# A change to a kernel

A Trainium2 kernel in raw Bass. Each change is traced through the code before it is run; then its result is given, and at the end why.

## The inputs

From the reference program:

~~~python
kernel_name = 'mk_pixart_resid_d1_seqx_r4_e6dc56'
~~~

The reference program's inputs, by name, type and shape:

~~~text
x: float32 [4, 512, 256]
cond_1024: float32 [4, 256]
ctx_1024: float32 [4, 512, 256]
mask_BxS_bf0: bool [4, 512]
mask_BxS2_bf0: bool [4, 512]
L0_xcond_n1_w: float32 [6, 512, 256]
L0_xcond_n1_b: float32 [6, 512]
L0_xcond_n2_w: float32 [6, 512, 256]
L0_xcond_n2_b: float32 [6, 512]
L0_xcond_n3_w: float32 [6, 512, 256]
L0_xcond_n3_b: float32 [6, 512]
L0_xcond_qkv_w: float32 [6, 768, 256]
L0_xcond_so_w: float32 [6, 256, 256]
L0_xcond_cq_w: float32 [6, 256, 256]
L0_xcond_ck_w: float32 [6, 256, 256]
L0_xcond_cv_w: float32 [6, 256, 256]
L0_xcond_co_w: float32 [6, 256, 256]
L0_xcond_f1_w: float32 [6, 1024, 256]
L0_xcond_f1_b: float32 [6, 1024]
L0_xcond_f2_w: float32 [6, 256, 1024]
L0_xcond_f2_b: float32 [6, 256]
L0_ffn_router_w: float32 [256, 8]
L0_ffn_router_b: float32 [8]
L0_ffn_w1: float32 [8, 256, 512]
L0_ffn_b1: float32 [8, 512]
L0_ffn_w2: float32 [8, 512, 256]
L0_ffn_b2: float32 [8, 256]
~~~

## The kernel

This version passes the check below. Parts that the changes do not touch are left out, as marked.

~~~python
from contextlib import ExitStack
import numpy as np
import concourse.bass as bass
from concourse import mybir
F32, BF16, U8, U32 = mybir.dt.float32, mybir.dt.bfloat16, mybir.dt.uint8, mybir.dt.uint32
ALU, ACT, AX = mybir.AluOpType, mybir.ActivationFunctionType, mybir.AxisListType.X
NL, D, H, DFF, HD = 6, 256, 16, 1024, 16
B, S = 4, 512
T = B * S
NE, FE, CAP = 8, 512, 640
P = 128
# ... lines 12 to 19 stand in the diff
CHUNK_PLACES = {
    "HV": [1, 3], "T1": [4, 5, 6, 7], "HT": [5, 6], "HQ": [7, 8], "HK": [10, 11],
    "T2": [11, 12], "O": [13, 14], "LT": [19, 20],
}
# ... lines 24 to 47 left out
class Place:
    def __init__(self):
        self.layer = 0
    def at(self, count, per_layer):
# ... lines 52 to 56 left out
def run_slots(eng, place, head0, slot):
# ... lines 58 to 67 left out
    slot(2 * NJ, p2=True, p1=False, tail=True, head=False)
    slot(2 * NJ + 1, p2=False, p1=False, tail=True, head=False)
def build(nc, a, out):
    with ExitStack() as top:
        sb = lambda name, shape, dt=F32: top.enter_context(nc.sbuf_tensor(name, shape, dt))
        x = sb("x", [P, NT, D])
        mod = sb("mod", [P, 3 * NL, 4, B])
        ident = sb("ident", [P, P])
# ... lines 76 to 84 stand in the diff
        sem = lambda name: ctx.enter_context(nc.semaphore(name))
        NN = 3 * NL
        NG = -(-NN // 4)
        condT = sb("condT", [P, KD, 32])
        nw = sb("nw", [P, NN, KD, 2 * D])
        nb = sb("nb", [P, NN, 4])
        gb = sb("gb", [P, NG, 2 * D])
        mask8 = sb("mask8", [2 * B, S // 4], U32)
        st = sb("pst", [P, NT, 6])
        mv = sb("pmv", [P, NT, 2])
        lnv = sb("plnv", [P, NT])
        y0 = sb("py0", [P, NT])
        ve = sb("pve", [P, NT])
        t1 = sb("pt1", [P, NT])
        ps = ctx.enter_context(nc.psum_tensor("pps", [P, 8, 512], F32))
# ... lines 100 to 124 left out
        def _(pool):
            pool.memset(condT[:, :, :], 0.0).then_inc(s_condz, 1)
            pool.memset(ident[:, :], 0.0).then_inc(s_const, 1)
            pool.memset(identb[:, :], 0.0).then_inc(s_const, 1)
            pool.memset(eps[:, :], EPS).then_inc(s_const, 1)
# ... lines 130 to 134 left out
        def _(pe):
            pe.wait_ge(s_cond, 16)
            for g in range(NG):
                pe.wait_ge(s_nw[g], 16 * min(4, NN - 4 * g))
                for k in range(KD):
                    for j in range(4):
                        mm = nc.tensor.matmul(ps[32 * j:32 * j + 32, g, :], condT[:, k, :], nw[:, min(4 * g + j, NN - 1), k, :],
                                              start=(k == 0), stop=(k == KD - 1))
                mm.then_inc(s_gb, 1)
            pe.wait_ge(s_const, 5)
            for g in range(NG):
# ... lines 146 to 148 left out
                for m in range(4):
                    tr = nc.tensor.transpose(ps[:, 5 + g % 2, m * P:(m + 1) * P], gb[:, g, m * P:(m + 1) * P], ident[:, :])
                tr.then_inc(s_gbT, 1)
        @blk.scalar
        def _(act):
            act.preload_act_table_set(EXP_SET)
            for g in range(NG):
                act.wait_ge(s_gb, g + 1)
                nc.scalar.activation(gb[:, g, :], ps[:, g, :], ACT.Copy).then_inc(s_gbc, 1)
            act.wait_ge(s_const, 5)
            act.wait_ge(s_rs, 1)
            nc.scalar.activation(lnv[:, :], mv[:, :, 1], ACT.Ln, bias=eps[:, 0:1]).then_inc(s_rs, 1)
            act.wait_ge(s_rs, 2)
            nc.scalar.activation(y0[:, :], lnv[:, :], ACT.Exp, scale=-0.5).then_inc(s_rs, 1)
        @blk.vector
        def _(dve):
            n = [0]
            def link(ins):
                n[0] += 1
                ins.then_inc(s_d, 1)
                dve.wait_ge(s_d, n[0])
            dve.wait_ge(s_mask, 32)
            nc.vector.tensor_scalar(maskrow[:, :], mask8[:, :].bitcast(U8), MASKED, None, ALU.mult).then_inc(s_d, 1)
            n[0] += 1
            dve.wait_ge(s_x, 16)
            for t in range(NT):
                ins = nc.vector.bn_stats(st[:, t, :], x[:, t, :])
                ins.then_inc(s_d, 1)
            n[0] += NT
            dve.wait_ge(s_d, n[0])
            for t in range(NT):
                nc.vector.bn_aggr(mv[:, t, :], st[:, t, :]).then_inc(s_d, 1)
            n[0] += NT
            dve.wait_ge(s_d, n[0])
            nc.vector.tensor_scalar(ve[:, :], mv[:, :, 1], EPS, None, ALU.add).then_inc(s_rs, 1)
# ... lines 184 to 187 left out
            for t in range(NT):
                ins = nc.vector.tensor_scalar(x[:, t, :], x[:, t, :], mv[:, t, 0:1], y0[:, t:t + 1],
                                              ALU.subtract, ALU.mult)
                ins.then_inc(s_d, 1)
            n[0] += NT
            dve.wait_ge(s_nb, 16)
            for g in range(NG):
                dve.wait_ge(s_gbT, g + 1)
                w = min(4, NN - 4 * g)
                for m in range(4):
                    src = ps[:, 5 + g % 2, m * P:m * P + 32 * w].rearrange("p (j c) -> p j c", j=w)[:, :, 0:B]
                    ins = nc.vector.tensor_tensor(mod[:, 4 * g:4 * g + w, m, :], src,
                                                  nb[:, 4 * g:4 * g + w, m:m + 1].to_broadcast([P, w, B]), ALU.add)
                    if m == 3:
                        ins.then_inc(s_gbfree, 1)
                    else:
                        ins.then_inc(s_d, 1)
                        n[0] += 1
# ... lines 206 to 212 stand in the diff
        wself = sb("wself", [P, 4, KD, D])
        wcross = sb("wcross", [P, 4, KD, D])
        wf1 = sb("wf1", [P, KD, DFF])
        wf2 = sb("wf2", [P, FT, D])
        f1b = sb("f1b", [P, FT])
        f2b = sb("f2b", [P, D])
        qs = [sb(f"qstack{i}", [ROWS, H, S], BF16) for i in range(2)]
        ks = [sb(f"kstack{i}", [ROWS, H, S], BF16) for i in range(2)]
# ... lines 221 to 241 left out
        mv = sb("mv", [P, TT, 2])
        lnv = sb("lnv", [P, TT])
        y0 = sb("y0", [P, TT])
        ve = sb("ve", [P, TT])
        fence_at = sb("fence_at", [P, 1])
        bounce = [nc.dram_tensor(f"bounce{i}", (3, D, S), BF16, kind="Internal").ap() for i in range(2)]
# ... lines 248 to 335 left out
        def norms(place, k, what, add=0):
# ... lines 337 to 344 left out
        def _(sp):
# ... lines 346 to 353 left out
            def load_cross_ffn(k):
# ... lines 355 to 359 left out
                sp.dma_start(f2b[:, :], at_layer("f2b", k).to_broadcast([P, D])).then_inc(s_wffn, 16)
# ... lines 361 to 373 left out
            def load_stack(j, hf):
# ... lines 375 to 380 left out
                for w, (stack, order) in enumerate(((qs, Q_PARTS), (ks, K_PARTS))):
                    for r, part in enumerate(order):
                        sp.dma_start(stack[j % 2][HD * r:HD * (r + 1), heads, :],
                                     bounce[w][part].rearrange("(c h) n -> c h n", h=H)[:, heads, :]).then_inc(s_stack[hf], 16)
                row = j % NJ
                sp.dma_start(ks[j % 2][MASK_ROW:MASK_ROW + 1, heads, :],
                             maskrow[row:row + 1, None, :].to_broadcast([1, 8, S])).then_inc(s_stack[hf], 16)
# ... lines 388 to 395 left out
            def slot(k, p2, p1, tail, head):
# ... lines 397 to 400 left out
                if head and is_cross(k + 1):
                    wait_filled(sp, place, k, "HV", 1)
                    b = (k + 1) % B
                    sp.dma_start(ctxT[:, :, :], a["ctxT"].rearrange("(k p) n -> p k n", p=P)[:, :, b * S:(b + 1) * S]).then_inc(s_ctx, 16)
# ... lines 405 to 411 left out
                if head:
                    write_parts(k + 1)
                    load_stack(k + 1, 0)
                if p1:
# ... lines 416 to 421 stand in the diff
            place = Place()
            def stack_ones(i):
                pool.memset(qs[i][MASK_ROW:ROWS, :, :], 1.0).then_inc(s_init, 1)
                pool.memset(ks[i][MASK_ROW:ROWS, :, :], 1.0).then_inc(s_init, 1)
            stack_ones(0)
            pool.wait_ge(s_init, 2)
            def split(k, j, w):
# ... lines 429 to 433 left out
                nc.gpsimd.tensor_tensor(rot[:, 0, :], ropep[:, 0, :], ropep[:, 1, :], ALU.subtract).then_inc(s_rot, 1)
                nc.gpsimd.tensor_tensor(rot[:, 1, :], ropep[:, 2, :], ropep[:, 3, :], ALU.add).then_inc(s_rot, 1)
                pool.wait_ge(s_hi, done + 1)
                nc.gpsimd.tensor_tensor(rot[:, :, :], rot[:, :, :], parts[:, 0, :, :], ALU.subtract).then_inc(s_r1, 1)
                pool.wait_ge(s_mid, done + 1)
                nc.gpsimd.tensor_tensor(parts[:, 2, :, :], rot[:, :, :], parts[:, 1, :, :], ALU.subtract).then_inc(s_low, 1)
# ... lines 440 to 445 left out
            def slot(k, p2, p1, tail, head):
# ... lines 447 to 449 left out
                if tail and is_cross(k - 2):
                    j = k - 2
                    tiles = slice(TT * (j % B), TT * (j % B + 1))
                    pool.wait_ge(s_xnat, norms(place, k, "LT", 1))
                    pool.wait_ge(s_wffn, place.at(64 * (j // NJ + 1), 64))
                    nc.gpsimd.tensor_tensor(x[:, tiles, :], x[:, tiles, :], f2b[:, None, :].to_broadcast([P, TT, D]),
                                            ALU.add).then_inc(s_bias, 1)
            run_slots(pool, place, head0, slot)
        @blk.tensor
        def _(pe):
            place = Place()
            def begin(k, what, c):
                n = number[(k, what, c)]
                if n >= 2:
                    pe.wait_ge(s_read[n % 2], place.at(n // 2, CHUNKS_PER_LAYER // 2))
                return side[:, n % 2, :]
            def transposes(bank, tiles):
                for i, tile in enumerate(tiles):
                    tr = nc.tensor.transpose(bank[:, i * P:(i + 1) * P], tile, ident[:, :])
                tr.then_inc(s_full, 1)
            def project_T(bank, w, act_T, m):
                for k in range(KD):
                    mm = nc.tensor.matmul(bank, w[:, k, m * P:(m + 1) * P], act_T[:, k, :], start=(k == 0), stop=(k == KD - 1))
                mm.then_inc(s_full, 1)
            def project(bank, w, act_T, t0, nk):
                for i in range(2):
                    t = t0 + i
                    for k in range(nk):
                        mm = nc.tensor.matmul(bank[:, i * D:(i + 1) * D], act_T[:, k, t * P:(t + 1) * P], w[:, k, :],
                                              start=(k == 0), stop=(k == nk - 1))
                mm.then_inc(s_full, 1)
            def side_work(k, what, c):
# ... lines 482 to 515 left out
                elif what == "M":
                    j = k - 1 if c == 1 else k
                    pe.wait_ge(s_mpart, place.jobs(j, 2) + c + 1)
                    bank = begin(k, what, c)
                    for t in range(TT):
                        mm = nc.tensor.matmul(bank[0:16, t * P:(t + 1) * P], mpart[:, c, t, :, :].rearrange("p a b -> p (a b)"),
                                              identb[:, :], start=True, stop=True)
                    mm.then_inc(s_full, 1)
                elif what == "F1":
# ... lines 525 to 529 left out
                    bank = begin(k, what, c)
                    for i in range(2):
                        f = 2 * cc + i
                        for kk in range(KD):
                            mm = nc.tensor.matmul(bank[:, i * D:(i + 1) * D], wf1[:, kk, f * P:(f + 1) * P],
# ... lines 535 to 552 left out
            def pv(j, u):
# ... lines 554 to 557 left out
                for i in range(4):
                    h = 4 * g + i
                    mm = nc.tensor.matmul(psv[32 * i:32 * i + 32, 0, :], v[j % B][:, kt, (HD + 1) * h:(HD + 1) * h + 32],
# ... lines 561 to 593 left out
        def _(act):
            place = Place()
            act.preload_act_table_set(EXP_SET)
            def exp(j, u, i):
# ... lines 598 to 601 left out
                nc.scalar.activation(prob[:, 4 * (u % 2) + i, :], ps2[:, slot_of(j, n, RING2), :], ACT.Exp,
                                     scale=HD ** -0.5).then_inc(s_prob, 1)
# ... lines 604 to 637 left out
            def side_work(k, what, c):
                if what in ("HT", "LT"):
                    modulate(k, what, c)
                elif what == "T2":
                    wait_filled(act, place, k, what, c)
                    bank, read = bank_of(k, what, c)
                    nc.scalar.activation(aT[:, c, :], bank, ACT.Copy).then_inc(read, 1)
                elif what == "HV":
                    wait_filled(act, place, k, what, c)
                    bank, read = bank_of(k, what, c)
# ... lines 648 to 650 left out
                elif what == "M":
                    j = k - 1 if c == 1 else k
                    wait_filled(act, place, k, what, c)
                    bank, read = bank_of(k, what, c)
# ... lines 655 to 657 left out
                elif what == "F1":
                    wait_filled(act, place, k, what, c)
                    bank, read = bank_of(k, what, c)
                    for i in range(2):
                        f = 2 * (c % 4) + i
                        ins = nc.scalar.activation(hT[:, f, :], bank[:, i * D:(i + 1) * D], ACT.Gelu, bias=f1b[:, f:f + 1])
# ... lines 664 to 674 left out
            def slot(k, p2, p1, tail, head):
                plan = slot_chunks(k)
                ffn = tail and is_cross(k - 2)
                for u in range(SLOT_UNITS):
                    for i in range(4):
# ... lines 680 to 687 left out
                        at = 2 * u + CHUNK_STEPS.index(i)
# ... lines 689 to 704 left out
        def _(dve):
# ... lines 706 to 734 left out
            def normed(k, what, t):
                j = k - 2 if what == "LT" else k + 1
                ins = nc.vector.tensor_scalar(xnat[:, t, :], x[:, TT * (j % B) + t, :], mv[:, t, 0:1], y0[:, t:t + 1],
                                              ALU.subtract, ALU.mult)
                if t == TT - 1:
                    ins.then_inc(s_xnat, 1)
# ... lines 741 to 745 left out
            def shift_parts(j, hf):
                dve.wait_ge(s_p1free, place.jobs(j, 64) + 32 * (hf + 1))
                wait_step(step(nc.vector.tensor_copy(mpart[:, hf, :, 0, :], negmax[:, hf, :, :])))
                wait_step(step(nc.vector.tensor_tensor(mres[:, hf, :, :], negmax[:, hf, :, :], mpart[:, hf, :, 0, :], ALU.subtract)))
                nc.vector.tensor_copy(mpart[:, hf, :, 1, :], mres[:, hf, :, :]).then_inc(s_mpart, 1)
            def side_work(k, what, c):
# ... lines 752 to 754 left out
                bank, read = bank_of(k, what, c)
                if what == "T1":
                    heads = bank.rearrange("p (h e) -> p h e", h=H)
                    wait_step(step(nc.vector.reciprocal(recip[:, c, :], heads[:, :, HD])))
                    nc.vector.tensor_tensor(anat[:, c, :].rearrange("p (h d) -> p h d", h=H), heads[:, :, 0:HD],
                                            recip[:, c, :, None].to_broadcast([P, H, HD]), ALU.mult).then_inc(read, 1)
                elif what in ("HQ", "HK"):
# ... lines 762 to 767 left out
                    first, second = (cos, sin) if c == 0 else (sin, cos)
                    nc.vector.tensor_tensor(ropep[:, c, :], bank, first[:, :], ALU.mult)
                    nc.vector.tensor_tensor(ropep[:, 2 + c, :], bank, second[:, :], ALU.mult).then_inc(read, 1)
                else:
                    j = k - 2
                    t0 = TT * (j % B) + 2 * c
                    if what == "F2" and c == 0:
                        dve.wait_ge(s_bias, place.at(cross_before(j) + 1, B))
                    nc.vector.tensor_tensor(x[:, t0:t0 + 2, :], x[:, t0:t0 + 2, :], bank.rearrange("p (t d) -> p t d", t=2),
                                            ALU.add).then_inc(read, 1)
# ... lines 778 to 788 left out
            def slot(k, p2, p1, tail, head):
# ... lines 790 to 795 left out
                for u in range(SLOT_UNITS):
                    for i in range(TT):
# ... lines 798 to 801 left out
                        at = 4 * u + i
                        for what, wanted in (("HT", head), ("LT", ffn)):
# ... lines 804 to 812 left out
                            for t in range(TT):
                                if at == steps_of["tiles"][t]:
# ... lines 815 to 817 left out
                        at = 2 * u + CHUNK_STEPS.index(i)
                        for what, c in plan[at]:
                            side_work(k, what, c)
                if p1:
# ... lines 822 to 841 stand in the diff
        y0 = sb("ey0", [P, NT])
        ve = sb("eve", [P, NT])
        lg = sb("lg", [P, NT, NE])
        pr = sb("pr", [P, NT, NE])
        mx = sb("mx", [P, NT])
        top = sb("top", [P, NT, NE])
# ... lines 848 to 853 stand in the diff
        ones = sb("ones", [P, P], BF16)
# ... lines 855 to 868 stand in the diff
        s_z = sem("e_z")
        s_zTf = sem("e_zT_filled")
        s_zTr = sem("e_zT_read")
        s_logit = sem("e_logit")
        s_max = sem("e_max")
# ... lines 874 to 893 stand in the diff
            for i in range(NT // TT):
                tiles = slice(TT * i, TT * (i + 1))
# ... lines 896 to 917 stand in the diff
            pool.memset(upper[:, :], 1.0).then_inc(s_const, 1)
            pool.memset(base[:, 0, :], 0.0).then_inc(s_const, 1)
            for e in range(NE):
                pool.memset(lane[:, e:e + 1], float(e)).then_inc(s_const, 1)
# ... lines 922 to 927 stand in the diff
                tt, k = divmod(n, KD)
                pe.wait_ge(s_z, TT * tt + TT)
# ... lines 930 to 939 stand in the diff
                                          start=(k == 0), stop=(k == KD - 1))
            mm.then_inc(s_logit, 1)
            pe.wait_ge(s_pick, 1)
            pe.wait_ge(s_const, 4 + NE)
# ... lines 944 to 990 stand in the diff
            act.wait_ge(s_var, 1)
            nc.scalar.activation(lnv[:, :], mv[:, :, 1], ACT.Ln, bias=eps[:, 0:1]).then_inc(s_ln, 1)
            act.wait_ge(s_ln, 1)
            nc.scalar.activation(y0[:, :], lnv[:, :], ACT.Exp, scale=-0.5).then_inc(s_guess, 1)
            for n in range(NT // TT * KD):
                tt, k = divmod(n, KD)
                act.wait_ge(s_zTf, n + 1)
# ... lines 998 to 1021 stand in the diff
            def link(ins):
                steps[0] += 1
                ins.then_inc(s_d, 1)
                dve.wait_ge(s_d, steps[0])
            def each(make, n=NT):
                for t in range(n):
                    ins = make(t)
                    if t < n - 1:
                        steps[0] += 1
                        ins.then_inc(s_d, 1)
                link(ins)
# ... lines 1033 to 1039 stand in the diff
            dve.wait_ge(s_guess, 1)
            dve.wait_ge(s_var, 1)
            link(nc.vector.scalar_tensor_tensor(lnv[:, :], y0[:, :], -0.5, y0[:, :], ALU.mult, ALU.mult))
# ... lines 1043 to 1052 stand in the diff
            link(nc.vector.tensor_reduce(mx[:, :], lg[:, :, :], AX, ALU.max))
            nc.vector.tensor_tensor(lg[:, :, :], lg[:, :, :], wide(mx), ALU.subtract).then_inc(s_max, 1)
            dve.wait_ge(s_exp, 1)
            link(nc.vector.tensor_reduce(mx[:, :], pr[:, :, :], AX, ALU.add))
            link(nc.vector.reciprocal(lnv[:, :], mx[:, :]))
            link(nc.vector.tensor_tensor(pr[:, :, :], pr[:, :, :], wide(lnv), ALU.mult))
            each(lambda t: nc.vector.max(top[:, t, :], pr[:, t, :]))
            each(lambda t: nc.vector.max_index(idx[:, t, :], top[:, t, :], pr[:, t, :]))
            link(nc.vector.tensor_copy(idxf[:, :, :], idx[:, :, 0:2]))
            dve.wait_ge(s_const, 3 + NE)
            for i in range(2):
                link(nc.vector.tensor_tensor(pick[:, i, :, :], lane[:, None, :].to_broadcast([P, NT, NE]),
                                             idxf[:, :, i:i + 1].to_broadcast([P, NT, NE]), ALU.is_equal))
            nc.vector.tensor_tensor(pickb[:, :, :], pick[:, 0, :, :], pick[:, 1, :, :], ALU.add).then_inc(s_pick, 1)
# ... lines 1067 to 1113 stand in the diff
    g = {n: np.asarray(v) for n, v in inputs.items()}
    w = lambda n: g["L0_xcond_" + n]
    c = np.ascontiguousarray
    T_ = lambda m: m.transpose(0, 2, 1)
    order = np.arange(D).reshape(H, 2, HD // 2).transpose(1, 2, 0).reshape(-1)
    qkv = w("qkv_w")
    cos, sin = rope_tables()
    arrays = {
# ... lines 1122 to 1132 left out
        "f1b": c(w("f1_b").reshape(NL, FT, P).transpose(0, 2, 1)),
        "f2b": c(w("f2_b")),
        "cos": cos,
        "sin": sin,
        "rw": c(g["L0_ffn_router_w"]),
        "rb": c(g["L0_ffn_router_b"].reshape(1, NE)),
# ... lines 1139 to 1145 stand in the diff
    out = nc.dram_tensor("out", (T, D), F32, kind="ExternalOutput").ap()
    nc.disable_value_cache = True
    build(nc, aps, out)
    result = run_bass_kernel_spmd(nc, [{"in_" + n: v for n, v in arrays.items()}], core_ids=[0])
    return result.results[0]["out"].reshape(B, S, D)
~~~

## The check

Each version is built for the chip and then run in the instruction-level simulator with its race detector on. The run must end, and the outputs must be finite and agree with the reference within bounds. A version can fail by a data race, a semaphore race, a deadlock, NaN or inf, wrong values, a read of memory that it has not written, or a refusal by the build. The simulator fills memory that was never written with NaN and refuses most reads of bytes that still belong to an earlier tile. The race detector takes semaphore waits and drains, with what follows from them, as order. Queue order serves between TensorE's matmuls and transposes, except in the row-tile case below; on another engine it does not order a compute instruction's write after an earlier compute instruction's read, whatever the distance. It also counts as data races, when nothing orders them, two engines on one PSUM bank and 32-partition quadrant, reads included; two matmuls from different row tiles of one tiling mode into one bank and quadrant; and two Pool instructions in which different Q7 cores both read or both write the same 16 partitions, the cores being counted from each operand's start partition. A wait on an engine's compute instruction covers its earlier compute instructions. Most reads of SBUF or PSUM bytes last written under another tensor's name are refused, padding included.

## Change 1, to the kernel above

~~~diff
--- before.py
+++ after.py
@@ -12,8 +12,11 @@
 KD = D // P
 TT = S // P
 NT = T // P
+CT = CAP // P
 NJ = 2 * B
 EPS = 1e-5
+ROW = D + 4
+PAD_DMAS = NE + 1
 RING1 = 3
 RING2 = 2
 CHUNK_STEPS = (0, 2)
@@ -76,9 +79,12 @@
         identb = sb("identb", [P, P], BF16)
         eps = sb("eps", [P, 1])
         maskrow = sb("maskrow", [2 * B, S], BF16)
+        rows = nc.dram_tensor("expert_rows", (NE * CAP + T, ROW), F32, kind="Internal").ap()
+        acc = nc.dram_tensor("token_sums", (T + CAP, D), F32, kind="Internal").ap()
+        s_pad = top.enter_context(nc.semaphore("empty_rows_set"))
         prepare(nc, a, x, mod, ident, identb, eps, maskrow)
-        layers(nc, a, x, mod, ident, identb, eps, maskrow)
-        experts(nc, a, x, ident, eps, out)
+        layers(nc, a, x, mod, ident, identb, eps, maskrow, rows, acc, s_pad)
+        experts(nc, a, x, ident, eps, out, rows, acc, s_pad)
 def prepare(nc, a, x, mod, ident, identb, eps, maskrow):
     with ExitStack() as ctx:
         sb = lambda name, shape, dt=F32: ctx.enter_context(nc.sbuf_tensor(name, shape, dt))
@@ -206,7 +212,7 @@
             dve.wait_ge(s_gbfree, NG)
             dve.wait_ge(s_d, n[0])
             link(nc.vector.tensor_scalar(mod[:, :, 0:2, :], mod[:, :, 0:2, :], 1.0, None, ALU.add))
-def layers(nc, a, x, mod, ident, identb, eps, maskrow):
+def layers(nc, a, x, mod, ident, identb, eps, maskrow, rows, acc, s_pad):
     with ExitStack() as ctx:
         sb = lambda name, shape, dt=F32: ctx.enter_context(nc.sbuf_tensor(name, shape, dt))
         sem = lambda name: ctx.enter_context(nc.semaphore(name))
@@ -416,6 +422,11 @@
                     shift_rows(k, k, 0)
                 if head:
                     load_stack(k + 1, 1)
+                e = k - NJ - 2
+                if 0 <= e < NE:
+                    sp.dma_start(rows[e * CAP:(e + 1) * CAP, :], a["empty"]).then_inc(s_pad, 16)
+                if e == NE:
+                    sp.dma_start(acc[T:T + CAP, :], a["empty"][:, 0:D]).then_inc(s_pad, 16)
             run_slots(sp, place, head0, slot)
         @blk.gpsimd
         def _(pool):
@@ -822,20 +833,26 @@
                     shift_parts(k, 1)
             steps_at_loop = [0]
             run_slots(dve, place, head0, slot)
-def experts(nc, a, x, ident, eps, out):
+def experts(nc, a, x, ident, eps, out, rows, acc, s_pad):
     with ExitStack() as ctx:
         sb = lambda name, shape, dt=F32: ctx.enter_context(nc.sbuf_tensor(name, shape, dt))
         sem = lambda name: ctx.enter_context(nc.semaphore(name))
         xin = sb("xin", [P, NT, D])
-        z = sb("z", [P, NT, D])
+        zrow = sb("zrow", [P, NT, ROW])
         zT = sb("zT", [P, KD, T])
         rw = sb("rw", [P, KD, NE])
         rb = sb("rb", [P, NE])
-        b2 = sb("b2", [NE, D])
+        b2 = sb("b2", [P, NE, D])
         b1 = sb("b1", [P, NE, FE // P])
+        token = sb("token", [P, NT], U32)
         w1 = sb("w1", [P, 2, KD, FE])
         w2 = sb("w2", [P, 2, FE // P, D])
-        hg = sb("hg", [P, 2, FE // P, S])
+        xg = sb("xg", [P, 3, CT, ROW])
+        gT = sb("gT", [P, 2, KD, 3 * P])
+        hg = sb("hg", [P, 2, FE // P, 3 * P])
+        yb = sb("yb", [P, 2, CT, D])
+        gate = sb("gate", [P, NE, CT])
+        first = sb("first", [P, NE, CT])
         st = sb("est", [P, NT, 6])
         mv = sb("emv", [P, NT, 2])
         lnv = sb("elnv", [P, NT])
@@ -848,6 +865,7 @@
         idx = sb("idx", [P, NT, NE], U32)
         idxf = sb("idxf", [P, NT, 2])
         lane = sb("lane", [P, NE])
+        tokenf = sb("tokenf", [P, NT])
         pick = sb("pick", [P, 2, NT, NE])
         pickb = sb("pickb", [P, NT, NE], BF16)
         upper = sb("upper", [P, P], BF16)
@@ -855,14 +873,17 @@
         base = sb("base", [P, NT, NE])
         rank = sb("rank", [P, NT, NE])
         tot = sb("tot", [P, NT, NE])
-        we = sb("we", [P, NE, NT])
-        wT = sb("wT", [NE, T])
+        at = sb("at", [P, 2, NT])
+        kept = sb("kept", [P, 2, NT])
+        goal = sb("goal", [P, 2, NT])
+        goalu = sb("goalu", [P, 2, NT], U32)
         ps = ctx.enter_context(nc.psum_tensor("eps8", [P, 8, 512], F32))
         s_xin = [sem(f"e_xin{i}") for i in range(NT // TT)]
         s_small = sem("e_small")
         s_w = [sem(f"e_weights{i}") for i in range(2)]
         s_const = sem("e_const")
-        s_add = sem("e_sum")
+        s_sum = sem("e_sum")
+        s_acc = sem("e_acc_set")
         s_var = sem("e_var")
         s_ln = sem("e_ln")
         s_guess = sem("e_guess")
@@ -874,20 +895,24 @@
         s_exp = sem("e_exp")
         s_pick = sem("e_pick")
         s_count = sem("e_counts")
-        s_we = sem("e_gate")
-        s_wTf = sem("e_wT_filled")
-        s_wTr = sem("e_wT_read")
-        s_b2 = sem("e_b2")
-        s_b2r = sem("e_b2_read")
+        s_goal = sem("e_rows_chosen")
+        s_sent = sem("e_rows_sent")
+        s_xg = [sem(f"e_rows_loaded{i}") for i in range(3)]
+        s_gTf = sem("e_gT_filled")
+        s_gTr = sem("e_gT_read")
+        s_gate = sem("e_gate")
         s_hf = sem("e_h_filled")
         s_g = sem("e_gelu")
         s_yf = sem("e_y_filled")
         s_yr = sem("e_y_read")
+        s_yg = sem("e_y_gated")
+        s_add = sem("e_added")
         s_d = sem("e_dve")
         s_out = sem("e_out")
         FTE = FE // P
-        CH = T // S
         blk = ctx.enter_context(nc.Block())
+        PARTS = [(e, h) for e in range(NE) for h in range(2)]
+        tiles_of = lambda h: range(3) if h == 0 else range(3, CT)
         @blk.sync
         def _(sp):
             x_tiles = a["x"].rearrange("(t p) d -> p t d", p=P)
@@ -896,22 +921,34 @@
                 sp.dma_start(xin[:, tiles, :], x_tiles[:, tiles, :]).then_inc(s_xin[i], 16)
             sp.dma_start(rw[:, :, :], a["rw"].rearrange("(k p) e -> p k e", p=P)).then_inc(s_small, 16)
             sp.dma_start(rb[:, :], a["rb"].to_broadcast([P, NE])).then_inc(s_small, 16)
-            sp.dma_start(b2[:, :], a["b2"]).then_inc(s_small, 16)
+            sp.dma_start(token[:, :], a["token"]).then_inc(s_small, 16)
             sp.dma_start(b1[:, :, :], a["b1"]).then_inc(s_small, 16)
-            def load(e, i):
-                sp.dma_start(w1[:, i, :, :], e(a["w1"]).rearrange("e (k p) f -> p (e k) f", p=P)).then_inc(s_w[i], 16)
-                sp.dma_start(w2[:, i, :, :], e(a["w2"]).rearrange("e (k p) f -> p (e k) f", p=P)).then_inc(s_w[i], 16)
-            load(lambda ap: ap[0:1], 0)
-            load(lambda ap: ap[1:2], 1)
-            with sp.Fori(0, NE // 2 - 1) as pair:
-                for i in range(2):
-                    sp.wait_ge(s_yf, pair * (2 * 2 * CH) + (i + 1) * 2 * CH)
-                    load(lambda ap: ap[bass.ds(pair * 2 + (2 + i), 1)], i)
-            out_tiles = out.rearrange("(t p) d -> p t d", p=P)
-            for n in range(2 * CH):
-                sp.wait_ge(s_yr, (NE - 1) * 2 * CH + n + 1)
-                sp.dma_start(out_tiles[:, 2 * n:2 * n + 2, :], x[:, 2 * n:2 * n + 2, :]).then_inc(s_out, 16)
-            sp.wait_ge(s_out, 16 * 2 * CH)
+            sp.dma_start(b2[:, :, :].rearrange("p e d -> p (e d)"), a["b2"].to_broadcast([P, NE * D])).then_inc(s_small, 16)
+            def load_weights(e):
+                sp.dma_start(w1[:, e % 2, :, :], a["w1"][e].rearrange("(k p) f -> p k f", p=P)).then_inc(s_w[e % 2], 16)
+                sp.dma_start(w2[:, e % 2, :, :], a["w2"][e].rearrange("(k p) f -> p k f", p=P)).then_inc(s_w[e % 2], 16)
+            def load_rows(e):
+                sp.dma_start(xg[:, e % 3, :, :], rows[e * CAP:(e + 1) * CAP, :].rearrange("(j p) c -> p j c", p=P)).then_inc(s_xg[e % 3], 16)
+            for i in range(NT // TT):
+                tiles = slice(TT * i, TT * (i + 1))
+                sp.wait_ge(s_sum, i + 1)
+                sp.dma_start(acc[0:T, :].rearrange("(t p) d -> p t d", p=P)[:, tiles, :], x[:, tiles, :]).then_inc(s_acc, 16)
+            load_weights(0)
+            load_weights(1)
+            sp.wait_ge(s_sent, 16 * 2 * NT)
+            for e in range(3):
+                load_rows(e)
+            for e in range(2, NE):
+                sp.wait_ge(s_yf, 3 * (e - 2) + 3)
+                load_weights(e)
+                if e + 1 < NE:
+                    sp.wait_ge(s_add, 16 * CT * (e - 1))
+                    load_rows(e + 1)
+            sp.wait_ge(s_add, 16 * CT * NE)
+            for i in range(4):
+                part = slice(i * (T // 4), (i + 1) * (T // 4))
+                sp.dma_start(out[part, :].rearrange("(p t) d -> p (t d)", p=P), acc[part, :].rearrange("(p t) d -> p (t d)", p=P)).then_inc(s_out, 16)
+            sp.wait_ge(s_out, 16 * 4)
         @blk.gpsimd
         def _(pool):
             pool.memset(ones[:, :], 1.0).then_inc(s_const, 1)
@@ -922,6 +959,20 @@
             pool.wait_ge(s_const, 3 + NE)
             pool.affine_select(out=upper[:, :], in_=upper[:, :], compare_op=ALU.is_gt, fill=0.0, base=0,
                                pattern=[[1, P]], channel_multiplier=-1).then_inc(s_const, 1)
+            pool.wait_ge(s_pad, PAD_DMAS * 16)
+            pool.wait_ge(s_goal, 1)
+            for t in range(NT):
+                for i in range(2):
+                    pool.indirect_dma_start(rows, bass.IndirectOffsetOnAxis(goalu[:, i, t:t + 1], 0), zrow[:, t, :], None).then_inc(s_sent, 16)
+            pool.wait_ge(s_acc, 16 * (NT // TT))
+            for e in range(NE):
+                pool.wait_ge(s_xg[e % 3], 16 * (e // 3 + 1))
+                for j in range(CT):
+                    pool.wait_ge(s_yg, e * CT + j + 1)
+                    if j == 0 and e > 0:
+                        pool.wait_ge(s_add, 16 * CT * e)
+                    pool.indirect_dma_start(acc, bass.IndirectOffsetOnAxis(xg[:, e % 3, j, D:D + 1].bitcast(U32), 0), yb[:, e % 2, j, :], None,
+                                            compute_op=ALU.add).then_inc(s_add, 16)
         @blk.tensor
         def _(pe):
             for n in range(NT // TT * KD):
@@ -930,10 +981,10 @@
                 if n >= 2:
                     pe.wait_ge(s_zTr, n - 1)
                 for i in range(TT):
-                    tr = nc.tensor.transpose(ps[:, n % 2, i * P:(i + 1) * P], z[:, TT * tt + i, k * P:(k + 1) * P], ident[:, :])
+                    tr = nc.tensor.transpose(ps[:, n % 2, i * P:(i + 1) * P], zrow[:, TT * tt + i, k * P:(k + 1) * P], ident[:, :])
                 tr.then_inc(s_zTf, 1)
             pe.wait_ge(s_zTr, NT // TT * KD)
-            pe.wait_ge(s_small, 64)
+            pe.wait_ge(s_small, 80)
             for t in range(NT):
                 for k in range(KD):
                     mm = nc.tensor.matmul(ps[:, 2, t * NE:(t + 1) * NE], zT[:, k, t * P:(t + 1) * P], rw[:, k, :],
@@ -944,47 +995,53 @@
             picks = pickb[:, :, :].rearrange("p t e -> p (t e)")
             nc.tensor.matmul(ps[:, 3, 0:NT * NE], upper[:, :], picks, start=True, stop=True)
             nc.tensor.matmul(ps[:, 4, 0:NT * NE], ones[:, :], picks, start=True, stop=True).then_inc(s_count, 1)
-            pe.wait_ge(s_we, 1)
-            for t in range(NT):
-                tr = nc.tensor.transpose(ps[0:NE, 4 + t // 4, (t % 4) * P:(t % 4 + 1) * P], we[:, :, t], ident[:, :])
-            tr.then_inc(s_wTf, 1)
-            pe.wait_ge(s_wTr, 4)
-            for n in range(NT // 2):
-                if n >= 4:
-                    pe.wait_ge(s_b2r, n - 3)
-                for i in range(2):
-                    t = 2 * n + i
-                    mm = nc.tensor.matmul(ps[:, 4 + n % 4, i * D:(i + 1) * D], wT[:, t * P:(t + 1) * P], b2[:, :], start=True, stop=True)
-                mm.then_inc(s_b2, 1)
-            pe.wait_ge(s_b2r, NT // 2)
-            def pair(e0, first):
-                for i in range(2):
-                    for c in range(CH):
-                        n = i * CH + c
-                        chunk = e0 * CH + n
-                        if c == 0:
-                            pe.wait_ge(s_w[i], e0 * 16 + 32)
-                        for f in range(FTE):
-                            if not (first and n == 0):
-                                pe.wait_ge(s_g, chunk * FTE + (f + 1 - FTE))
-                            for k in range(KD):
-                                mm = nc.tensor.matmul(ps[:, f, :], w1[:, i, k, f * P:(f + 1) * P], zT[:, k, c * S:(c + 1) * S],
-                                                      start=(k == 0), stop=(k == KD - 1))
-                            mm.then_inc(s_hf, 1)
-                        for m in range(2):
-                            if not (first and n < 2):
-                                pe.wait_ge(s_yr, chunk * 2 + (m - 3))
-                            for q in range(2):
-                                for f in range(FTE):
-                                    if m == 0 and q == 0:
-                                        pe.wait_ge(s_g, chunk * FTE + (f + 1))
-                                    t = 2 * m + q
-                                    mm = nc.tensor.matmul(ps[:, 4 + 2 * (n % 2) + m, q * D:(q + 1) * D], hg[:, n % 2, f, t * P:(t + 1) * P],
-                                                          w2[:, i, f, :], start=(f == 0), stop=(f == FTE - 1))
-                            mm.then_inc(s_yf, 1)
-            pair(0, True)
-            with pe.Fori(1, NE // 2) as p:
-                pair(p * 2, False)
+            pe.wait_ge(s_goal, 1)
+            def gather_T(n):
+                e, h = PARTS[n]
+                if h == 0:
+                    pe.wait_ge(s_xg[e % 3], 16 * (e // 3 + 1))
+                for k in range(KD):
+                    if n:
+                        pe.wait_ge(s_gTr, KD * (n - 1) + k + 1)
+                    for i, j in enumerate(tiles_of(h)):
+                        tr = nc.tensor.transpose(ps[:, k, i * P:(i + 1) * P], xg[:, e % 3, j, k * P:(k + 1) * P], ident[:, :])
+                    tr.then_inc(s_gTf, 1)
+            def hidden(n):
+                e, h = PARTS[n]
+                cols = P * len(tiles_of(h))
+                pe.wait_ge(s_gTr, KD * (n + 1))
+                if h == 0:
+                    pe.wait_ge(s_w[e % 2], 32 * (e // 2 + 1))
+                for f in range(FTE):
+                    if n:
+                        pe.wait_ge(s_g, FTE * (n - 1) + f + 1)
+                    for k in range(KD):
+                        mm = nc.tensor.matmul(ps[:, 2 + f, 0:cols], w1[:, e % 2, k, f * P:(f + 1) * P], gT[:, n % 2, k, 0:cols],
+                                              start=(k == 0), stop=(k == KD - 1))
+                    mm.then_inc(s_hf, 1)
+            def outputs(n):
+                e, h = PARTS[n]
+                tiles = list(tiles_of(h))
+                for i, j in enumerate(tiles):
+                    m = 3 * e + j // 2 if h == 0 else 3 * e + 2
+                    bank = ps[:, 6 + m % 2, :]
+                    col = D * (i % 2)
+                    if col == 0 and m >= 2:
+                        pe.wait_ge(s_yr, m - 1)
+                    for f in range(FTE):
+                        if i == 0:
+                            pe.wait_ge(s_g, FTE * n + f + 1)
+                        mm = nc.tensor.matmul(bank[:, col:col + D], hg[:, n % 2, f, i * P:(i + 1) * P], w2[:, e % 2, f, :],
+                                              start=(f == 0), stop=(f == FTE - 1))
+                    if i % 2 == 1 or i == len(tiles) - 1:
+                        mm.then_inc(s_yf, 1)
+            gather_T(0)
+            hidden(0)
+            for n in range(len(PARTS)):
+                if n + 1 < len(PARTS):
+                    gather_T(n + 1)
+                    hidden(n + 1)
+                outputs(n)
         @blk.scalar
         def _(act):
             act.preload_act_table_set(EXP_SET)
@@ -998,24 +1055,25 @@
                 nc.scalar.activation(zT[:, k, tt * S:(tt + 1) * S], ps[:, n % 2, :], ACT.Copy).then_inc(s_zTr, 1)
             act.wait_ge(s_max, 1)
             nc.scalar.activation(pr[:, :, :], lg[:, :, :], ACT.Exp).then_inc(s_exp, 1)
-            act.wait_ge(s_wTf, 1)
-            for i in range(4):
-                nc.scalar.activation(wT[:, i * S:(i + 1) * S], ps[0:NE, 4 + i, :], ACT.Copy).then_inc(s_wTr, 1)
-            def pair(e0, first):
-                for i in range(2):
-                    for c in range(CH):
-                        n = i * CH + c
-                        chunk = e0 * CH + n
-                        for f in range(FTE):
-                            act.wait_ge(s_hf, chunk * FTE + (f + 1))
-                            if f == 0 and not (first and n < 2):
-                                act.wait_ge(s_yf, chunk * 2 - 2)
-                            bias = b1[:, i, f:f + 1] if first else \
-                                b1[:, bass.ds(e0 + i, 1), f:f + 1].rearrange("p a b -> p (a b)")
-                            nc.scalar.activation(hg[:, n % 2, f, :], ps[:, f, :], ACT.Gelu, bias=bias).then_inc(s_g, 1)
-            pair(0, True)
-            with act.Fori(1, NE // 2) as p:
-                pair(p * 2, False)
+            def gelu(n):
+                e, h = PARTS[n]
+                cols = P * len(tiles_of(h))
+                for f in range(FTE):
+                    act.wait_ge(s_hf, FTE * n + f + 1)
+                    if f == 0 and n >= 2:
+                        act.wait_ge(s_yf, 3 * (n // 2 - 1) + (2 if h == 0 else 3))
+                    nc.scalar.activation(hg[:, n % 2, f, 0:cols], ps[:, 2 + f, 0:cols], ACT.Gelu, bias=b1[:, e, f:f + 1]).then_inc(s_g, 1)
+            def gated(n):
+                e, h = PARTS[n]
+                act.wait_ge(s_gate, e + 1)
+                for j in tiles_of(h):
+                    act.wait_ge(s_yr, 3 * e + j // 2 + 1 if h == 0 else 3 * e + 3)
+                    nc.scalar.activation(yb[:, e % 2, j, :], yb[:, e % 2, j, :], ACT.Copy, scale=gate[:, e, j:j + 1]).then_inc(s_yg, 1)
+            gelu(0)
+            for n in range(len(PARTS)):
+                if n + 1 < len(PARTS):
+                    gelu(n + 1)
+                gated(n)
         @blk.vector
         def _(dve):
             steps = [0]
@@ -1033,7 +1091,8 @@
             for i in range(NT // TT):
                 tiles = slice(TT * i, TT * (i + 1))
                 dve.wait_ge(s_xin[i], 16)
-                link(nc.vector.tensor_tensor(x[:, tiles, :], x[:, tiles, :], xin[:, tiles, :], ALU.add))
+                nc.vector.tensor_tensor(x[:, tiles, :], x[:, tiles, :], xin[:, tiles, :], ALU.add).then_inc(s_sum, 1)
+            dve.wait_ge(s_sum, NT // TT)
             each(lambda t: nc.vector.bn_stats(st[:, t, :], x[:, t, :]))
             each(lambda t: nc.vector.bn_aggr(mv[:, t, :], st[:, t, :]))
             nc.vector.tensor_scalar(ve[:, :], mv[:, :, 1], EPS, None, ALU.add).then_inc(s_var, 1)
@@ -1043,10 +1102,12 @@
             link(nc.vector.tensor_tensor(lnv[:, :], lnv[:, :], ve[:, :], ALU.mult))
             link(nc.vector.scalar_tensor_tensor(y0[:, :], lnv[:, :], 1.5, y0[:, :], ALU.add, ALU.mult))
             for t in range(NT):
-                nc.vector.tensor_scalar(z[:, t, :], x[:, t, :], mv[:, t, 0:1], y0[:, t:t + 1],
+                nc.vector.tensor_scalar(zrow[:, t, 0:D], x[:, t, :], mv[:, t, 0:1], y0[:, t:t + 1],
                                         ALU.subtract, ALU.mult).then_inc(s_z, 1)
             wide = lambda ap: ap[:, :, None].to_broadcast([P, NT, NE])
-            dve.wait_ge(s_small, 64)
+            dve.wait_ge(s_small, 80)
+            link(nc.vector.tensor_copy(zrow[:, :, D:D + 1].rearrange("p t c -> p (t c)").bitcast(U32), token[:, :]))
+            link(nc.vector.tensor_copy(tokenf[:, :], token[:, :]))
             dve.wait_ge(s_logit, 1)
             link(nc.vector.tensor_tensor(lg[:, :, :], ps[:, 2, 0:NT * NE].rearrange("p (t e) -> p t e", e=NE),
                                          rb[:, None, :].to_broadcast([P, NT, NE]), ALU.add))
@@ -1067,47 +1128,68 @@
             link(nc.vector.tensor_tensor(mx[:, :], top[:, :, 0], top[:, :, 1], ALU.add))
             link(nc.vector.tensor_scalar(mx[:, :], mx[:, :], 1e-9, None, ALU.max))
             link(nc.vector.reciprocal(lnv[:, :], mx[:, :]))
-            link(nc.vector.tensor_tensor(pr[:, :, :], pr[:, :, :], wide(lnv), ALU.mult))
-            dve.wait_ge(s_pick, 1)
-            link(nc.vector.tensor_tensor(pr[:, :, :], pr[:, :, :], pickb[:, :, :], ALU.mult))
+            link(nc.vector.tensor_copy(zrow[:, :, D + 1:D + 2], idxf[:, :, 0:1]))
+            link(nc.vector.tensor_tensor(zrow[:, :, D + 2:D + 4], top[:, :, 0:2], lnv[:, :, None].to_broadcast([P, NT, 2]), ALU.mult))
             dve.wait_ge(s_count, 1)
             link(nc.vector.tensor_copy(tot[:, :, :], ps[:, 4, 0:NT * NE].rearrange("p (t e) -> p t e", e=NE)))
             for t in range(1, NT):
                 link(nc.vector.tensor_tensor(base[:, t, :], base[:, t - 1, :], tot[:, t - 1, :], ALU.add))
             link(nc.vector.tensor_tensor(rank[:, :, :], base[:, :, :], ps[:, 3, 0:NT * NE].rearrange("p (t e) -> p t e", e=NE), ALU.add))
-            nc.vector.scalar_tensor_tensor(we[:, :, :].rearrange("p e t -> p t e"), rank[:, :, :], float(CAP), pr[:, :, :],
-                                           ALU.is_lt, ALU.mult).then_inc(s_we, 1)
-            for n in range(NT // 2):
-                dve.wait_ge(s_b2, n + 1)
-                nc.vector.tensor_tensor(x[:, 2 * n:2 * n + 2, :], x[:, 2 * n:2 * n + 2, :],
-                                        ps[:, 4 + n % 4, :].rearrange("p (t d) -> p t d", t=2), ALU.add).then_inc(s_b2r, 1)
-            dve.wait_ge(s_b2r, NT // 2)
-            dve.wait_ge(s_we, 1)
-            def pair(e0, first):
-                for i in range(2):
-                    for c in range(CH):
-                        n = i * CH + c
-                        chunk = e0 * CH + n
-                        for m in range(2):
-                            dve.wait_ge(s_yf, chunk * 2 + (m + 1))
-                            if not (first and i == 0):
-                                dve.wait_ge(s_yr, chunk * 2 + (m + 1 - 2 * CH))
-                            for q in range(2):
-                                t = TT * c + 2 * m + q
-                                gate = we[:, i, t:t + 1] if first else \
-                                    we[:, bass.ds(e0 + i, 1), t:t + 1].rearrange("p a b -> p (a b)")
-                                ins = nc.vector.scalar_tensor_tensor(x[:, t, :], ps[:, 4 + 2 * (n % 2) + m, q * D:(q + 1) * D], gate,
-                                                                     x[:, t, :], ALU.mult, ALU.add)
-                            ins.then_inc(s_yr, 1)
-            pair(0, True)
-            with dve.Fori(1, NE // 2) as p:
-                pair(p * 2, False)
+            link(nc.vector.tensor_tensor(pick[:, :, :, :], pick[:, :, :, :], rank[:, None, :, :].to_broadcast([P, 2, NT, NE]), ALU.mult))
+            link(nc.vector.tensor_reduce(at[:, :, :], pick[:, :, :, :], AX, ALU.add))
+            link(nc.vector.tensor_scalar(kept[:, :, :], at[:, :, :], float(CAP), None, ALU.is_lt))
+            link(nc.vector.tensor_scalar(tokenf[:, :], tokenf[:, :], float(NE * CAP), None, ALU.add))
+            by_pick = idxf[:, :, :].rearrange("p t i -> p i t")
+            link(nc.vector.scalar_tensor_tensor(goal[:, :, :], by_pick, float(CAP), at[:, :, :], ALU.mult, ALU.add))
+            spare = tokenf[:, None, :].to_broadcast([P, 2, NT])
+            link(nc.vector.tensor_tensor(goal[:, :, :], goal[:, :, :], spare, ALU.subtract))
+            link(nc.vector.tensor_tensor(goal[:, :, :], goal[:, :, :], kept[:, :, :], ALU.mult))
+            link(nc.vector.tensor_tensor(goal[:, :, :], goal[:, :, :], spare, ALU.add))
+            nc.vector.tensor_copy(goalu[:, :, :], goal[:, :, :]).then_inc(s_goal, 1)
+            def gates(e):
+                dve.wait_ge(s_xg[e % 3], 16 * (e // 3 + 1))
+                g0, g1 = xg[:, e % 3, :, D + 2], xg[:, e % 3, :, D + 3]
+                link(nc.vector.tensor_scalar(first[:, e, :], xg[:, e % 3, :, D + 1], float(e), None, ALU.is_equal))
+                link(nc.vector.tensor_tensor(gate[:, e, :], g0, first[:, e, :], ALU.mult))
+                link(nc.vector.tensor_scalar(first[:, e, :], first[:, e, :], -1.0, 1.0, ALU.mult, ALU.add))
+                link(nc.vector.tensor_tensor(first[:, e, :], first[:, e, :], g1, ALU.mult))
+                nc.vector.tensor_tensor(gate[:, e, :], gate[:, e, :], first[:, e, :], ALU.add).then_inc(s_gate, 1)
+            def read_T(n):
+                e, h = PARTS[n]
+                cols = P * len(tiles_of(h))
+                for k in range(KD):
+                    dve.wait_ge(s_gTf, KD * n + k + 1)
+                    if k == 0 and n >= 2:
+                        dve.wait_ge(s_hf, FTE * (n - 1))
+                    nc.vector.tensor_copy(gT[:, n % 2, k, 0:cols], ps[:, k, 0:cols]).then_inc(s_gTr, 1)
+            def biased(n):
+                e, h = PARTS[n]
+                if h == 0 and e >= 2:
+                    dve.wait_ge(s_add, 16 * CT * (e - 1))
+                for first_tile, count in (((0, 2), (2, 1)) if h == 0 else ((3, 2),)):
+                    m = 3 * e + (first_tile // 2 if h == 0 else 2)
+                    dve.wait_ge(s_yf, m + 1)
+                    nc.vector.tensor_tensor(yb[:, e % 2, first_tile:first_tile + count, :],
+                                            ps[:, 6 + m % 2, 0:count * D].rearrange("p (t d) -> p t d", t=count),
+                                            b2[:, e:e + 1, :].to_broadcast([P, count, D]), ALU.add).then_inc(s_yr, 1)
+            gates(0)
+            read_T(0)
+            for n in range(len(PARTS)):
+                if n + 1 < len(PARTS):
+                    if n % 2 == 1:
+                        gates((n + 1) // 2)
+                    read_T(n + 1)
+                biased(n)
 def rope_tables():
     half = HD // 2
     inv = np.float32(1.0) / np.power(np.float32(10000.0), (np.arange(half, dtype=np.float32) / np.float32(half))).astype(np.float32)
     ang = (np.arange(S, dtype=np.float32)[:, None] * inv.astype(np.float32)).astype(np.float32)
     rows = np.repeat(ang.T, H, axis=0).astype(np.float64)
     return np.cos(rows).astype(np.float32), np.sin(rows).astype(np.float32)
+def empty_rows():
+    rows = np.zeros((CAP, ROW), np.float32)
+    rows[:, D] = (T + np.arange(CAP, dtype=np.uint32)).view(np.float32)
+    return rows
 def kernel(**inputs):
     import concourse.bacc as bacc
     from concourse.bass_utils import run_bass_kernel_spmd
@@ -1139,7 +1221,9 @@
         "w1": c(g["L0_ffn_w1"]),
         "b1": c(g["L0_ffn_b1"].reshape(NE, FE // P, P).transpose(2, 0, 1)),
         "w2": c(g["L0_ffn_w2"]),
-        "b2": c(g["L0_ffn_b2"]),
+        "b2": c(g["L0_ffn_b2"].reshape(1, NE * D)),
+        "token": c(np.arange(T, dtype=np.uint32).reshape(NT, P).T),
+        "empty": empty_rows(),
     }
     nc = bacc.Bacc("TRN2", target_bir_lowering=False, num_devices=1)
     aps = {n: nc.dram_tensor("in_" + n, v.shape, mybir.dt.from_np(v.dtype), kind="ExternalInput").ap() for n, v in arrays.items()}
~~~

### Trace

1. Hunks in order.
 - Constants: CT = 640/128 = 5, ROW = 260, PAD_DMAS = NE + 1 = 9.
 - build: DRAM `rows` (7168 x 260), DRAM `acc` (2688 x 256), semaphore `s_pad`, passed on to layers and experts.
 - layers, SP slot: padding DMAs into `rows` and `acc[T:T+CAP]`, keyed by `e = k - NJ - 2`, counting `s_pad`.
 - experts allocation: zrow, b2, token, xg, gT, hg, yb, gate, first, tokenf, at, kept, goal, goalu; new semaphores.
 - experts SP: small loads, `acc[0:T]`, weights, row loads, copy to `out`.
 - Pool: `s_pad` wait, scatter into `rows`, accumulate into `acc`.
 - PE, ACT: per-expert parts on PSUM banks 0-7. DVE: goals, gates, gT copies, bias.
 - Host: empty_rows, token, flat b2.

2. Allocation. Per partition, experts holds roughly: xin 16384, zrow 16640, zT 16384, w1 16384 (2*2*512*4 = 8192; correction follows), w2 8192, xg 15600, gT 6144, hg 12288, yb 10240, b2 8192 bytes, beside x 16384.
 Correction: w1 is 8192 bytes. The sum is near 135 KiB plus small tiles, well below 208 KiB.

3. Padding DMAs: which slots issue them? The constants give B = 4, NJ = 2 * B = 8, NE = 8.
 `e = k - NJ - 2` is k - 10. `if 0 <= e < NE:` selects k = 10 to 17, one DMA into `rows[e*640:(e+1)*640]` and +16 each. `if e == NE:` selects k = 18 alone, for `acc[T:T+CAP]`.

4. Does slot 18 exist? run_slots ends with `slot(2 * NJ, p2=True, p1=False, tail=True, head=False)` and `slot(2 * NJ + 1, p2=False, p1=False, tail=True, head=False)`, which are k = 16 and k = 17. The second has neither p1 nor p2 and is the drain of the pipeline.
 The job numbering agrees: `j = k - 2` in a tail is at most 15, and jobs are numbered over two layers of eight (`j // NJ`, `j % B`). A slot 18 would be the tail of job 16, a third layer that this numbering does not have.
 Lines 58 to 67 are left out, so the loop's range is not printed; yet every printed use has k stop at 2 * NJ + 1.

5. Count. First padding slot k = 10, e = 0, s_pad 16; middle k = 14, e = 4, s_pad 80; last k = 17, e = 7, s_pad 128. `acc[T:T+CAP]` is never filled and no ninth increment comes.
 Could slots 10 to 17 run more than once, inside the layer loop? The counters `place.at(64 * (j // NJ + 1), 64)` suit a loop body of one layer, eight slots around k = 1 to 9, followed by the final layer with k up to 17. Then 10 to 17 run once each. The unseen range is the one thing this rests on.

6. Who needs the ninth? `pool.wait_ge(s_pad, PAD_DMAS * 16)` asks for 144. The printed incrementers of s_pad are only the two SP lines of step 3. 128 < 144, so Pool stops there for ever.

7. What follows from Pool stopping: no scatter into `rows`, so `s_sent` stays 0. SP stands at `sp.wait_ge(s_sent, 16 * 2 * NT)` = 512, so `load_rows` never runs and s_xg stays 0. PE stands in gather_T(0) at s_xg[0] >= 16, DVE in gates(0) at the same, ACT in gelu(0) at s_hf >= 1. No engine can move.

8. Does something fail before that point? Small loads: rw, rb, token, b1, b2 are five DMAs, 80, matching both `wait_ge(s_small, 80)`.
 Pool constants: ones, upper, base and eight lanes make 11 = 3 + NE; affine_select makes 12 = 4 + NE, which PE waits for.
 `s_sum`: four adds, one increment each; SP waits i + 1 and DVE waits for all four before bn_stats. Afterwards x is only read.

9. zrow before the scatter. Columns 0:256 are written by tensor_scalar with s_z, and PE transposes read only k*P to (k+1)*P with k < 2, so columns 256 to 259 are disjoint from them.
 Column D gets token as U32 to U32; the Trainium skill's vector page has DVE computing in fp32, exact below 2^24, and tokens stay below 2048. Columns D+1 to D+3 come from idxf and top times 1/sum. All are linked before s_goal.

10. Goals. pick times rank, summed over e, gives `at` for each choice; kept is at < 640; goal = (by_pick*640 + at - spare)*kept + spare, with spare = 5120 + token at most 7167, inside the 7168 rows. pick is rewritten only after pickb was made from it on DVE with links. `rank` takes one PSUM input, bank 3, after s_count. No fault here.

11. Past the stop, briefly. s_yf gives 3 per expert (tiles 0-1, 2, 3-4), matching m = 3e, 3e+1, 3e+2 and SP's 3*(e-2)+3.
 hg reuse: ACT for n >= 2 waits for the outputs of n - 2: n = 2 asks 2, n = 3 asks 3, which matches.
 yb reuse at e = 2 waits s_add 80, expert 0's five adds. xg slot 0 for e = 3 is loaded after s_add >= 16*5*1 = 80 (the e = 2 pass), when expert 0 is done. The order is closed by these counts, but none is reached.

12. If, against step 5, the loop repeated the padding slots, s_pad would pass 144, but `acc[T:T+CAP]` would still be unwritten. Empty rows carry token ids T + r, so accumulates there would read bytes never set.

13. Weighing: the missing ninth padding DMA leaves s_pad at 128 against a wait for 144 on every schedule, and this comes before any scatter. The forecast is a hang of all engines in experts; a read of unwritten `acc` rows is the lesser alternative of step 12.

Verdict before the run: it deadlocks (chance of passing: 4 in 100).

### Result

The version deadlocked.

~~~text
DeadlockException: Deadlock detected!
simulate(): machine quiescent with 37 timeline(s) still parked — deadlock:
  core 0 I-29855: parked on SemWait { wait: SyncWait { sync_type: semaphore, id: 174, ant_name: Some("e_rows_sent"), wait_mode: sem_ge_imm, wait_value: Some(512), wait_reg: None }, receive_overhead_ns: 0 }
  core 0 I-29908: parked on SemWait { wait: SyncWait { sync_type: semaphore, id: 100, ant_name: Some("empty_rows_set"), wait_mode: sem_ge_imm, wait_value: Some(144), wait_reg: None }, receive_overhead_ns: 8 }
  core 0 I-30269: parked on SemWait { wait: SyncWait { sync_type: semaphore, id: 175, ant_name: Some("e_rows_loaded0"), wait_mode: sem_ge_imm, wait_value: Some(16), wait_reg: None }, receive_overhead_ns: 29 }
  core 0 I-30870: parked on SemWait { wait: SyncWait { sync_type: semaphore, id: 181, ant_name: Some("e_h_filled"), wait_mode: sem_ge_imm, wait_value: Some(1), wait_reg: None }, receive_overhead_ns: 8 }
[cut]
~~~

## Trying a fix

Steps 3 to 6 found it: Pool is parked on empty_rows_set at 144, but slots 10 to 17 give 128; e_rows_sent 512 and the rest follow, message cut. The ninth DMA must run in slot 17, since earlier slots likely repeat per layer.

~~~diff
--- before.py
+++ after.py
@@ -426,5 +426,5 @@
                 if 0 <= e < NE:
                     sp.dma_start(rows[e * CAP:(e + 1) * CAP, :], a["empty"]).then_inc(s_pad, 16)
-                if e == NE:
+                if e == NE - 1:
                     sp.dma_start(acc[T:T + CAP, :], a["empty"][:, 0:D]).then_inc(s_pad, 16)
             run_slots(sp, place, head0, slot)
~~~

Slot 17 is printed as the last call, so e = 7 now issues both the last rows DMA and the acc DMA: nine increments, 144, and acc[T:T+CAP] is written before any accumulate. No tile is added. The counts of s_xg, s_yf, s_yr, s_yg and s_add close on a recount. The risk is what the stop hid: unordered indirect DMAs within one expert, a spare row hit by two scatters, or values. Chance of passing: 77 in 100.

The patched version passed the check.

The run confirms that the ninth DMA, moved into slot 17, completes the count; the patched version was not run on a chip. The patch fills `acc[T:T+CAP]` too, so it cures the fault, adds no wait and gives up nothing. "must run in slot 17" is false: any slot selected by `if 0 <= e < NE:` would do, for instance under `if e == 0:`. That earlier slots repeat per layer is a guess at left-out lines.

## Why change 1 failed

The deciding rule comes from the code: a wait is met only when the increments add up to the count that it names, here nine of 16 for 144. Before the change there was no `s_pad` and Pool had no wait on it, so the SP slots owed it no fixed total.

The Trainium skill's page on debugging hangs lists an unsatisfiable set of semaphore waits among the usual causes of a hang, so a chip would hang as well (not run).

The trace in hindsight. The forecast was right, and by the real cause: steps 3 to 6 decided it, and step 7 named the followers.

Three details are off, and none changes the verdict. The tiles listed in step 2, with w1 as corrected, come to 134,640 bytes, about 131.5 KiB and not 135 KiB. Step 5 calls k = 1 to 9 eight slots, but that is nine. Step 10 says that pickb was made "with links", but its instruction carries `.then_inc(s_pick, 1)` and no link; the rewrite of pick is ordered after it by the links of the DVE instructions between them, and also through `s_count`, which PE raises after its wait for `s_pick`.

Steps 4 and 5 rested on the left-out body of `run_slots`. The result settles that doubt, since a repeated padding slot or a slot 18 would have lifted the count above 128. Step 12's read of the unwritten `acc[T:T+CAP]` was conditional and was not met in this run; the patched version writes those rows in slot k = 17.

To carry over. When DMAs are spread over pipeline slots by an index such as `k - NJ - 2`, compute the index at the last slot that runs and compare the total of increments with the constant that the consumer waits for.
